# A change to a kernel

A Trainium2 kernel in raw Bass. Each change is traced through the code before it is run; then its result is given, and at the end why.

## The inputs

From the reference program:

~~~python
kernel_name = 'mk_xattn_ffn_d2_seqx_r8_188b6d'
~~~

The reference program's inputs, by name, type and shape:

~~~text
x: float32 [4, 256, 256]
itok_BxS_13_99985: int32 [4, 256]
ctx_2048: float32 [4, 256, 256]
L0_ffn_Wq: float32 [256, 256]
L0_ffn_Wk: float32 [256, 256]
L0_ffn_Wv: float32 [256, 256]
L0_ffn_Wo: float32 [256, 256]
L0_ffn_w_ln1: float32 [256]
L0_ffn_w_ln2: float32 [256]
L0_ffn_Wr: float32 [8, 256]
L0_ffn_Wg: float32 [8, 512, 256]
L0_ffn_Wu: float32 [8, 512, 256]
L0_ffn_Wd: float32 [8, 256, 512]
L1_xattn_w: float32 [256]
L1_xattn_u: float32 [256]
L1_ffn_w1: float32 [1024, 256]
L1_ffn_w2: float32 [256, 1024]
~~~

## The kernel

This version passes the check below. Parts that the changes do not touch are left out, as marked.

~~~python
import concourse.bass as bass
from concourse import mybir
from contextlib import ExitStack
def mixed_block_kernel(nc, x, ids, ctx_t, wqkv_t, wo_t, wr_t, wexp, ln1, ln2, decay, decay_row, bonus, w1_t, w2_t, out):
    F = mybir.dt.float32
    R = mybir.dt.float32r
    BF = mybir.dt.bfloat16
    I32 = mybir.dt.int32
    U32 = mybir.dt.uint32
    ALU = mybir.AluOpType
    ACT = mybir.ActivationFunctionType
    AX = mybir.AxisListType.X
    P = 128
    D = 256
    KC = D // P
    N = x.shape[0]
    NT = N // P
    B = 4
    S = N // B
    TB = S // P
    NE_A = ctx_t.shape[1]
    H = 16
    HD = D // H
    NE = wexp.shape[0]
    INTER = 512
    IC = INTER // P
    WE = wexp.shape[2]
# ... lines 28 to 31 left out
    EPS = 1e-5
    MAGIC = 12582912.0
    BIG = 1e30
    ctx = ExitStack()
    with ctx:
        base = ctx.enter_context(ExitStack())
        def sb(scope, name, shape, dt=F):
            return scope.enter_context(nc.sbuf_tensor(name, shape, dt))
# ... lines 40 to 46 left out
        wo = sb(base, "wo", [P, KC, D])
        wr = sb(base, "wr", [P, KC, NE])
        w1q = sb(base, "w1q", [P, KC, F1], BF)
        w2q = sb(base, "w2q", [P, FC, D], BF)
        ident = sb(base, "ident", [P, P])
        ident_b = sb(base, "ident_b", [P, P], BF)
        earlier = sb(base, "earlier", [P, P], BF)
# ... lines 54 to 73 left out
        neghalf = sb(base, "neghalf", [P, 1])
        stat6 = sb(base, "stat6", [P, 2, 6])
        mv = sb(base, "mv", [P, 5, NT, 2])
        rs = sb(base, "rs", [P, 5, NT])
        rs_tmp = sb(base, "rs_tmp", [P, 5, NT, 3])
        rs_qkv = sb(base, "rs_qkv", [P, NT])
        logit = sb(base, "logit", [P, NT, NE])
# ... lines 81 to 103 left out
        incl_i = sb(base, "incl_i", [P, NE], I32)
        slot_tok = sb(base, "slot_tok", [P, NSE], I32)
        wabs = sb(base, "wabs", [P, 2])
        wmean = sb(base, "wmean", [P, 2])
        wscale = sb(base, "wscale", [P, 2])
# ... lines 109 to 116 stand in the diff
        w2_raw = we_hi[:, WE + KC * F1:WE + KC * F1 + FC * D].bitcast(F)
        scope_a = ExitStack()
        ctx_hi = sb(scope_a, "ctx_hi", [P, KC, NE_A * D], R)
        ctx_lo = sb(scope_a, "ctx_lo", [P, KC, NE_A * D], R)
        a_h = sb(scope_a, "a_h", [P, 2, D])
        a_hi = sb(scope_a, "a_hi", [P, 2, KC, P], R)
        a_lo = sb(scope_a, "a_lo", [P, 2, KC, P], R)
        a_u = sb(scope_a, "a_u", [P, 2, D])
        a_sig = sb(scope_a, "a_sig", [P, 2, D])
        a_act = sb(scope_a, "a_act", [P, 2, D])
        a_acthi = sb(scope_a, "a_acthi", [P, 2, KC, P], R)
# ... lines 128 to 147 stand in the diff
        scope_q.close()
        scope_e = ExitStack()
        o_t = sb(scope_e, "o_t", [P, H // 4, S])
        h_tok = sb(scope_e, "h_tok", [P, 2, D])
        ho_t = sb(scope_e, "ho_t", [P, 2, KC, P])
        x2_n = sb(scope_e, "x2_n", [P, 2, D])
        x2_t = sb(scope_e, "x2_t", [P, 2, KC, P])
        scope_e.close()
        scope_b.close()
# ... lines 157 to 191 left out
        bank = [ctx.enter_context(nc.psum_tensor(f"bank{i}", [P, 512], F)) for i in range(8)]
        qk_dram = nc.dram_tensor("qk_dram", (B, 2, 2, D, S), F, kind="Internal").ap()
        xn_dram = nc.dram_tensor("xn_dram", (N, D), F, kind="Internal").ap()
# ... lines 195 to 200 left out
        in_expert = [sem(f"in_expert{i}") for i in range(RING)]
        split_done = sem("split_done")
# ... lines 203 to 206 left out
        stats_in = [sem(f"stats_in{i}") for i in range(5)]
        rstd_in = [sem(f"rstd_in{i}") for i in range(5)]
# ... lines 209 to 239 left out
        pack_in = [sem(f"pack_in{b}") for b in range(B)]
        pack_ones = sem("pack_ones")
        b_v = sem("b_v")
        b_vaug = sem("b_vaug")
        s_done = sem("s_done")
        max_done = sem("max_done")
        nm_tr = sem("nm_tr")
        nm_row = sem("nm_row")
        nm_in = [sem(f"nm_in{b}") for b in range(B)]
        st_done = sem("st_done")
        exp_done = sem("exp_done")
        mask_done = sem("mask_done")
        av_done = sem("av_done")
        o_copied = sem("o_copied")
        ep_ot = sem("ep_ot")
        ep_h = sem("ep_h")
        ep_ht = sem("ep_ht")
        ep_htc = sem("ep_htc")
        ep_wo = sem("ep_wo")
        ep_xn = sem("ep_xn")
        ep_xt = sem("ep_xt")
        ep_xtc = sem("ep_xtc")
        ep_lg = sem("ep_lg")
        ep_lgc = sem("ep_lgc")
        x12_in = sem("x12_in")
        xn_out = [sem(f"xn_out{i}") for i in range(2)]
# ... lines 266 to 307 left out
        d_gr = sem("d_gr")
        d_gtr = sem("d_gtr")
        d_gtc = sem("d_gtc")
        d_down = sem("d_down")
# ... lines 312 to 338 stand in the diff
        def values_of(b):
            return ctx_sb[:, :, b * S:(b + 1) * S]
        def keys_of(b):
            return bank[KEY_BANK[b]][:, :].rearrange("p (k t) -> p k t", k=KC)
        @block.sync
        def _(sp):
            xv = x.rearrange("(i p) d -> p i d", p=P)
            sp.dma_start(x_sb[:, 0:2, :], xv[:, 0:2, :]).then_inc(in_x[0], 16)
            sp.dma_start(ctx_sb[:, :, :], ctx_t.rearrange("(k p) e f -> p k (e f)", p=P)).then_inc(in_ctx, 16)
            sp.dma_start(ids_sb[:, :], ids).then_inc(in_small, 16)
            sp.dma_start(x_sb[:, 2:NT, :], xv[:, 2:NT, :]).then_inc(in_x[1], 16)
            for dst, src in ((ln1_sb, ln1), (ln2_row, ln2.to_broadcast([P, D])), (decay_sb, decay), (w_row, decay_row), (bonus_sb, bonus)):
                sp.dma_start(dst[:, :], src).then_inc(in_small, 16)
            sp.dma_start(wqkv[:, :, :], wqkv_t.rearrange("(k p) n -> p k n", p=P)).then_inc(in_attn_w, 16)
            sp.dma_start(wo[:, :, :], wo_t.rearrange("(k p) n -> p k n", p=P)).then_inc(in_attn_w, 16)
            sp.dma_start(wr[:, :, :], wr_t.rearrange("(k p) n -> p k n", p=P)).then_inc(in_attn_w, 16)
            sp.dma_start(w1_raw.rearrange("p (k n) -> p k n", k=KC), w1_t.rearrange("k p n -> p k n")).then_inc(in_ffn_w, 16)
            sp.dma_start(w2_raw.rearrange("p (k n) -> p k n", k=FC), w2_t.rearrange("k p n -> p k n")).then_inc(in_ffn_w, 16)
# ... lines 357 to 368 stand in the diff
                    for odd in range(2):
# ... lines 370 to 376 stand in the diff
                    sp.dma_start(qk_dram[b, qk].rearrange("l (k p) n -> p l k n", p=P),
                                 qk_parts[:, qk, :, :, :].bitcast(F)).then_inc(parts_out[b], 16)
            def store_max(b):
# ... lines 380 to 400 stand in the diff
                sp.wait_ge(m_y, done + 1)
                load_expert(e)
            for i in range(NT):
                sp.wait_ge(d_out, i + 1)
                sp.dma_start(out[i * P:(i + 1) * P, :], x_out[:, i % 2, :]).then_inc(out_done[i % 2], 16)
            for u in range(2):
                sp.wait_ge(out_done[u], 16 * (NT // 2))
        @block.gpsimd
        def _(pool):
            g = nc.gpsimd
            chain = [0]
            def link(ins):
                chain[0] += 1
                ins.then_inc(pool_chain, 1)
                pool.wait_ge(pool_chain, chain[0])
            def rsqrt(kind, i):
                pool.wait_ge(stats_in[kind], i + 1)
# ... lines 418 to 421 left out
            g.affine_select(out=ident[:, :], in_=ident[:, :], compare_op=ALU.not_equal, fill=1.0,
                            base=0, pattern=[[-1, P]], channel_multiplier=1).then_inc(consts, 1)
            for i in range(2):
                rsqrt(0, i).then_inc(rstd_in[0], 1)
# ... lines 426 to 432 left out
            for i in range(2, NT):
                rsqrt(0, i).then_inc(rstd_in[0], 1)
# ... lines 435 to 452 left out
            link(g.affine_select(out=causal[:, P:2 * P], in_=causal[:, P:2 * P], compare_op=ALU.is_ge,
                                 fill=-BIG, base=0, pattern=[[-1, P]], channel_multiplier=1))
            pool.sem_inc(consts, 1)
            g.memset(k_pack[0][:, :, :].bitcast(F), 1.0).then_inc(pack_ones, 1)
# ... lines 457 to 461 left out
            for i in range(NT):
                pool.wait_ge(a_y_in, i + 1)
                link(g.tensor_tensor(x_sb[:, i, :], x_sb[:, i, :], a_y[:, i % 2, 0, :], ALU.add))
                g.tensor_tensor(x_sb[:, i, :], x_sb[:, i, :], a_y[:, i % 2, 1, :], ALU.add).then_inc(a_x, 1)
                link(rsqrt(1, i))
                link(g.tensor_tensor(rs_tmp[:, 1, i, 1:2], rs[:, 1, i:i + 1], rs[:, 1, i:i + 1], ALU.mult))
                link(g.tensor_tensor(rs_tmp[:, 1, i, 1:2], rs_tmp[:, 1, i, 1:2], mv[:, 1, i, 1:2], ALU.mult))
                link(g.tensor_scalar(rs_tmp[:, 1, i, 1:2], rs_tmp[:, 1, i, 1:2], EPS, 1.0, ALU.add, ALU.mult))
                link(g.tensor_tensor(rs_tmp[:, 1, i, 2:3], rs_tmp[:, 1, i, 1:2], neghalf[:, :], ALU.pow))
                g.tensor_tensor(rs_qkv[:, i:i + 1], rs[:, 1, i:i + 1], rs_tmp[:, 1, i, 2:3], ALU.mult)\
# ... lines 472 to 478 stand in the diff
                r = e % RING
                hi = we_hi[:, r * WE:(r + 1) * WE]
                lo = we_lo[:, r * WE:(r + 1) * WE]
# ... lines 482 to 507 stand in the diff
            for s in range(NSLOT):
                if s >= 2:
                    pool.wait_ge(xg_in[s % 2], 16 * (s // 2))
                g.indirect_dma_start(xg[:, s, :], None, xn_dram,
                                     bass.IndirectOffsetOnAxis(slot_tok[:, s:s + 1], 0)).then_inc(xg_in[s % 2], 16)
            for e in range(RING, NE):
                split_expert(e)
            pool.wait_ge(stats_in[2], NT)
            for i in range(NT):
                g.tensor_tensor(x_sb[:, i, :], x_sb[:, i, :], res[:, i, :], ALU.add).then_inc(x12_in, 1)
# ... lines 518 to 520 left out
            def gather(i):
                if i >= YB:
                    pool.wait_ge(stats_in[3], i - YB + 1)
# ... lines 524 to 527 left out
            def c_times_v(b):
# ... lines 529 to 531 left out
                if b >= 2:
                    pool.wait_ge(c_ytr, TB * (b - 1))
                g.tensor_tensor(e_v[:, b % 2, :, :], e, values_of(b), ALU.mult).then_inc(c_ev, 1)
            def d_round(step):
                if step < NT:
                    pool.wait_ge(d_inv, step + 1)
                    g.tensor_scalar(q_h[:, step % 2, :], q_h[:, step % 2, :], q_inv[:, step, 0:1], MAGIC,
                                    ALU.mult, ALU.add).then_inc(d_hr, 1)
# ... lines 540 to 568 left out
        def _(act):
# ... lines 570 to 584 left out
            def a_shares2(i):
# ... lines 586 to 588 left out
                for e in range(2):
                    last = a.activation(a_y[:, i % 2, e, :], bank[2][:, e * D:(e + 1) * D], ACT.Copy,
                                        scale=emask[:, e, i:i + 1])
                last.then_inc(a_y01, 1)
            def b_turned(i):
                act.wait_ge(b_tr, i + 1)
                a.activation(h_t[:, :, i * P:(i + 1) * P], bank[6][:, 0:D].rearrange("p (k n) -> p k n", k=KC),
                             ACT.Copy).then_inc(b_ht, 1)
            def b_high(m):
# ... lines 598 to 601 left out
                a.activation(qk_parts[:, qk, 0, :, :], bank[7][:, :].rearrange("p (k n) -> p k n", k=KC),
                             ACT.Copy, scale=(HD ** -0.5 if qk == 0 else 1.0)).then_inc(b_hi, 1)
# ... lines 604 to 607 left out
            for i in range(NT + 4):
# ... lines 609 to 613 left out
                if i < NT:
# ... lines 615 to 617 left out
                    a.activation(a_acthi[:, i % 2, :, :].rearrange("p k n -> p (k n)"), bank[5][:, 0:D],
                                 ACT.Copy).then_inc(a_hi2_in, 1)
# ... lines 620 to 622 left out
                    a_first(i + 2)
                if i < NT:
                    a_shares2(i)
                if 2 <= i < NT + 2:
# ... lines 627 to 674 stand in the diff
                act.wait_ge(m_tr, s + 1)
                if not first:
                    act.wait_ge(m_u, s - 1)
                a.activation(xg_hi[:, u, :, :].rearrange("p k n -> p (k n)"), bank[0][:, 0:D],
                             ACT.Copy).then_inc(m_xhi, 1)
# ... lines 680 to 682 left out
            def m_ahigh(s, u):
                act.wait_ge(m_at, s + 1)
                a.activation(act_hi[:, u, :, :].rearrange("p k n -> p (k n)"), bank[5][:, :],
                             ACT.Copy).then_inc(m_ahi, 1)
            def m_result(s, u, first=False):
# ... lines 688 to 690 left out
                a.activation(y_sb[:, u, :], bank[6 + u][:, 0:D], ACT.Copy).then_inc(m_yc, 1)
# ... lines 692 to 755 left out
            def d_gelu_of(i):
# ... lines 757 to 759 left out
                for c in range(2):
                    act.wait_ge(d_up, 2 * i + c + 1)
                    a.activation(q_g[:, i % 3, c * 512:(c + 1) * 512], bank[2 + c][:, :], ACT.Gelu,
                                 scale=q_deq[:, i, 0:1]).then_inc(d_gelu, 1)
# ... lines 764 to 778 left out
        def _(dve):
            v = nc.vector
            chain = [0]
            def link(ins):
                chain[0] += 1
                ins.then_inc(dve_chain, 1)
                dve.wait_ge(dve_chain, chain[0])
# ... lines 786 to 858 left out
            def b_norm(i):
                dve.wait_ge(rstd_in[1], i + 1)
# ... lines 861 to 864 left out
            def b_low(m):
                qk = m % 2
                dve.wait_ge(b_hi, m + 1)
                v.scalar_tensor_tensor(qk_parts[:, qk, 1, :, :], bank[7][:, :].rearrange("p (k n) -> p k n", k=KC),
                                       HD ** -0.5 if qk == 0 else 1.0, qk_parts[:, qk, 0, :, :].bitcast(F),
                                       ALU.mult, ALU.subtract).then_inc(b_lo, 1)
            def quantise(step):
                j = step // 3
                raw, dst = ((w1_raw, w1q), (w2_raw, w2q))[j]
                if step % 3 == 0:
                    link(v.tensor_scalar(raw, raw, wscale[:, j:j + 1], MAGIC, ALU.mult, ALU.add))
                elif step % 3 == 1:
                    link(v.tensor_scalar(raw, raw, MAGIC + 1.0, MAGIC - 1.0, ALU.min, ALU.max))
                else:
                    last = v.tensor_scalar(dst[:, :, :].rearrange("p k n -> p (k n)"), raw, MAGIC, None, ALU.subtract)
                    if j == 1:
                        last.then_inc(w_quant, 1)
            def row_max(m):
                b, h = where(m)
# ... lines 884 to 893 stand in the diff
            a_low(0)
            a_low(1)
            for i in range(2, 4):
                stats(0, i, x_sb[:, i, :])
# ... lines 898 to 900 left out
            for i in range(NT + 4):
# ... lines 902 to 923 left out
                if i == 1:
                    dve.wait_ge(in_ffn_w, 32)
                    v.tensor_reduce(wabs[:, 0:1], w1_raw, AX, ALU.add, apply_absolute_value=True)
                    v.tensor_reduce(wabs[:, 1:2], w2_raw, AX, ALU.add, apply_absolute_value=True).then_inc(w_abs_in, 1)
# ... lines 928 to 931 left out
            def ep_norm(i):
                t = i % TB
                dve.wait_ge(ep_ot, i + 1)
                o = ep_banks(i)[0][:, :].rearrange("p (h c) -> p h c", h=H)
                link(v.reciprocal(rden[:, t, :], o[:, :, HD]))
                if i >= 2:
                    dve.wait_ge(ep_ht, i - 1)
                v.tensor_tensor(h_tok[:, t, :].rearrange("p (h d) -> p h d", h=H), o[:, :, 0:HD],
                                rden[:, t, :].unsqueeze(2).to_broadcast([P, H, HD]), ALU.mult).then_inc(ep_h, 1)
            def ep_add(i):
                dve.wait_ge(ep_wo, i + 1)
                link(v.tensor_tensor(res[:, i, :], ep_banks(i)[1][:, D:2 * D], res[:, i, :], ALU.add))
                link(v.bn_stats(stat6[:, i % 2, :], res[:, i, :]))
                v.bn_aggr(mv[:, 2, i, :], stat6[:, i % 2, :]).then_inc(stats_in[2], 1)
            def ep_rms(i):
                dve.wait_ge(rstd_in[2], i + 1)
                if i >= 2:
                    dve.wait_ge(ep_xt, i - 1)
                    dve.wait_ge(xn_out[i % 2], 16 * (i // 2))
                v.scalar_tensor_tensor(x2_n[:, i % 2, :], res[:, i, :], rs[:, 2, i:i + 1], ln2_row[:, :],
# ... lines 952 to 988 stand in the diff
                last = v.tensor_copy(sel_f[:, c, :], top8i[:, :, c])
            link(last)
            for c in range(2):
                last = v.tensor_tensor(onehot[:, c, :, :], iota_e[:, :, :],
                                       sel_f[:, c, :].unsqueeze(2).to_broadcast([P, NT, NE]), ALU.is_equal)
            link(last)
            v.tensor_tensor(picked[:, 0:NT, :], onehot[:, 0, :, :], onehot[:, 1, :, :], ALU.add).then_inc(picked_in, 1)
# ... lines 996 to 1016 left out
            for c in range(2):
# ... lines 1018 to 1021 left out
                v.tensor_tensor(slot_val[:, c, :, :], slot_eq[:, c, :, :],
                                tok_no[:, :].unsqueeze(2).to_broadcast([P, NT, NSE]), ALU.mult).then_inc(route_oh, 1)
# ... lines 1024 to 1100 left out
            def c_result(i):
                dve.wait_ge(c_guess, i + 1)
                r, low = c_rec[:, i % 2, :], c_low[:, i % 2, :]
# ... lines 1104 to 1161 left out
        def _(pe):
            t_ = nc.tensor
# ... lines 1164 to 1167 left out
            def transpose_d(dst, src, chunks=KC, idt=None):
                for k in range(chunks):
                    last = t_.transpose(dst[:, k * P:(k + 1) * P], src[:, k * P:(k + 1) * P],
                                        ident[:, :] if idt is None else idt)
                return last
# ... lines 1173 to 1207 left out
            def b_product(n):
# ... lines 1209 to 1214 left out
                pe.wait_ge(b_ht, TB * (b + 1))
                for m in range(KC):
                    for k in range(KC):
                        last = t_.matmul(bank[7][:, m * S:(m + 1) * S],
                                         wqkv[:, k, qk * D + m * P:qk * D + (m + 1) * P],
                                         h_t[:, k, b * S:(b + 1) * S], start=(k == 0), stop=(k == KC - 1))
                last.then_inc(b_qk, 1)
            def score_rows(m):
                b, h = where(m)
                if h == 0:
                    pe.wait_ge(pack_in[b], 192)
# ... lines 1226 to 1233 stand in the diff
                last.then_inc(s_done, 1)
            a_first(0)
            a_first(1)
            for c in range(2):
                a_upper(0, c)
            for i in range(NT + 4):
# ... lines 1240 to 1253 left out
                if i == 2:
                    pe.wait_ge(w_abs_in, 1)
                    pe.wait_ge(consts, 2)
                    t_.matmul(bank[7][:, 0:2], ones_f[:, :], wabs[:, :], start=True, stop=True).then_inc(w_tot, 1)
# ... lines 1258 to 1264 left out
                for m in heads[2:]:
                    score_rows(m)
            def v_proj(b):
                for t in range(TB):
                    for k in range(KC):
                        last = t_.matmul(bank[1][:, t * D:(t + 1) * D], h_t[:, k, b * S + t * P:b * S + (t + 1) * P],
                                         wqkv[:, k, 2 * D:3 * D], start=(k == 0), stop=(k == KC - 1))
                last.then_inc(b_v, 1)
# ... lines 1273 to 1363 stand in the diff
            for i in range(NT):
                reps = NT - i
                last = t_.matmul(bank[1][:, (i + 1) * NE:(NT + 1) * NE].rearrange("p (i e) -> p i e", i=reps),
                                 ones_b[:, :], picked[:, i:i + 1, :].to_broadcast([P, reps, NE]),
# ... lines 1368 to 1444 left out
            def c_keys(i):
                b, tt = i // TB, i % TB
                dst = keys_of(b)
# ... lines 1448 to 1454 left out
            def c_result(i):
# ... lines 1456 to 1462 left out
                for j, (st, now) in enumerate(((q_st, e_now), (p_st, e_v))):
                    for k in range(KC):
                        dst = bank[i % 2][:, (1 - j) * D + k * P:(1 - j) * D + (k + 1) * P]
# ... lines 1466 to 1519 left out
def kernel(**inputs):
# ... lines 1521 to 1525 left out
    P, D = 128, 256
    x = arr("x")
    wg, wu, wd = arr("L0_ffn_Wg"), arr("L0_ffn_Wu"), arr("L0_ffn_Wd")
    NE, INTER = wg.shape[0], wg.shape[1]
# ... lines 1530 to 1560 left out
~~~

## The check

Each version is built for the chip and then run in the instruction-level simulator with its race detector on. The run must end, and the outputs must be finite and agree with the reference within bounds. A version can fail by a data race, a semaphore race, a deadlock, NaN or inf, wrong values, a read of memory that it has not written, or a refusal by the build. The simulator fills memory that was never written with NaN and refuses most reads of bytes that still belong to an earlier tile.

## Change 1, to the kernel above

~~~diff
--- before.py
+++ after.py
@@ -109,8 +109,14 @@
         YB = 4
         yc = sb(base, "yc", [P, YB, 2, D])
         hc = sb(base, "hc", [P, 2, D])
+        RING = 3
+        scope_p = ExitStack()
+        ring_hi = sb(scope_p, "ring_hi", [P, RING * WE - H // 2 * S])
+        q_pack2 = sb(scope_p, "q_pack2", [P, H // 2, S], R)
+        ring_lo = sb(scope_p, "ring_lo", [P, RING * WE - H // 2 * S])
+        k_pack2 = sb(scope_p, "k_pack2", [P, H // 2, S], R)
+        scope_p.close()
         scope_w = ExitStack()
-        RING = 3
         we_hi = sb(scope_w, "we_hi", [P, RING * WE], R)
         we_lo = sb(scope_w, "we_lo", [P, RING * WE], R)
         w1_raw = we_hi[:, WE:WE + KC * F1].bitcast(F)
@@ -128,20 +134,23 @@
         a_actlo = sb(scope_a, "a_actlo", [P, 2, KC, P], R)
         a_y = sb(scope_a, "a_y", [P, 2, 2, D])
         scope_a.close()
-        CLEAR = 832
+        CLEAR = 832 - 4 * 3 * P
+        E_RING = 8
         scope_b = ExitStack()
         q_pack1 = sb(scope_b, "q_pack1", [P, H // 2, S], R)
         k_pack1 = sb(scope_b, "k_pack1", [P, H // 2, S], R)
-        E_sb = sb(scope_b, "E_sb", [P, 4, 3 * P])
+        E_sb = sb(scope_b, "E_sb", [P, E_RING, 3 * P])
         v_aug = sb(scope_b, "v_aug", [P, 2, TB, H, 2 * HD])
         junk = sb(scope_b, "junk", [P, 2, 3 * P], BF)
         negmax = sb(scope_b, "negmax", [P, 2, TB, H])
         negmax_t = sb(scope_b, "negmax_t", [H, S], R)
         rden = sb(scope_b, "rden", [P, 2, H])
-        clear = sb(scope_b, "clear", [P, CLEAR])
+        if CLEAR > 0:
+            clear = sb(scope_b, "clear", [P, CLEAR])
         q_pack0 = sb(scope_b, "q_pack0", [P, H // 2, S], R)
         k_pack0 = sb(scope_b, "k_pack0", [P, H // 2, S], R)
-        q_pack, k_pack = (q_pack0, q_pack1), (k_pack0, k_pack1)
+        q_pack = (q_pack0, q_pack1, q_pack2, q_pack0)
+        k_pack = (k_pack0, k_pack1, k_pack2, k_pack0)
         scope_q = ExitStack()
         qk_parts = sb(scope_q, "qk_parts", [P, 2, 2, KC, S], R)
         xn_b = sb(scope_q, "xn_b", [P, 2, D])
@@ -312,27 +321,38 @@
         d_out = sem("d_out")
         out_done = [sem(f"out_done{i}") for i in range(2)]
         block = ctx.enter_context(nc.Block())
-        NSTEP = B * H
-        S_FIRST, S_END = 3, 13
-        NM_STEP = 14
-        V_STEP = 11
+        NP = B * H // 2
+        HP = H // 2
+        ROWS = [[8, 9], [10], [11, 12], [13], [14, 15], [16], [17, 18], [19], [20, 21], [22], [23], [],
+                [24, 25], [26], [27, 28], [29], [30, 31]] + [[]] * (NP + HP - 17)
+        NM_AT = {5: 1, 11: 2, 17: 3}
         FIRST_HEADS = [0] * NT + [3, 6, 9, 12, H]
         W_PIECES = 4
-        AV_LAG = 3
-        EP_OT = [3, 5]
-        EP_HT = [6, 8]
-        EP_WO = [7, 9]
-        EP_XT = [11, 14]
-        EP_LG = [13, 15]
+        V_AT = 1
+        QUANT_AT = 2 * HP
+        SPLIT_AT = [2 * HP, 3 * HP]
+        EP_OT = [1, 2]
+        EP_HT = [2, 3]
+        EP_WO = [3, 4]
+        EP_RMS = [4, 5]
+        EP_XT = [5, 6]
+        EP_LG = [6, 7]
         def ep_banks(i):
             return (bank[2], bank[3]) if i == NT - 1 else (bank[0], bank[1])
-        def next_heads(h):
-            upto = [min(max(g - S_FIRST, 0) * H // (S_END - S_FIRST), H) for g in (h, h + 1)]
-            return range(*upto)
+        def x2_bank(i):
+            return ep_banks(i)[i % 2]
+        def row_banks(b):
+            return bank[0:2] if b == 0 else bank[2:4]
         def first_heads(i):
             return range(FIRST_HEADS[i], FIRST_HEADS[i + 1])
         def where(n):
             return n // H, n % H
+        def ep_tiles(m, at):
+            b, hp = m // HP, m % HP
+            return [(b - 1) * TB + t for t in range(TB) if b >= 1 and hp == at[t]]
+        def quad_at(m):
+            g = m // 2 - 1
+            return g if m % 2 == 0 and 0 <= g < NP // 2 else None
         KEY_BANK = [4, 5, 7, 3]
         EXP_BANK = [6, 2, 6, 2]
         G_LAG = 2
@@ -357,12 +377,12 @@
             def load_expert(e):
                 r = e % RING
                 sp.dma_start(we_lo[:, r * WE:(r + 1) * WE].bitcast(F), wexp[e]).then_inc(in_expert[r], 16)
-            for e in range(RING):
+            for e in range(RING - 1):
                 load_expert(e)
             def load_pack(b):
                 sp.wait_ge(parts_out[b], 32)
-                if b >= 2:
-                    sp.wait_ge(st_done, H * (b - 1))
+                if b == 3:
+                    sp.wait_ge(st_done, H)
                 else:
                     sp.wait_ge(pack_ones, b + 1)
                 for qk, pack, order in ((0, q_pack, (0, 1, 0)), (1, k_pack, (0, 0, 1))):
@@ -370,7 +390,7 @@
                         for c, part in enumerate(order):
                             r0 = 64 * odd + HD * c
                             src = qk_dram[b, qk, part].rearrange("(j o d) n -> o d j n", o=2, d=HD)[odd]
-                            sp.dma_start(pack[b % 2][r0:r0 + HD, :, :].bitcast(F), src).then_inc(pack_in[b], 16)
+                            sp.dma_start(pack[b][r0:r0 + HD, :, :].bitcast(F), src).then_inc(pack_in[b], 16)
             def store_parts(b):
                 for qk in range(2):
                     sp.wait_ge(b_lo, 2 * b + qk + 1)
@@ -380,21 +400,29 @@
                 sp.wait_ge(nm_row, b + 1)
                 for odd in range(2):
                     r0 = 64 * odd + 3 * HD
-                    sp.dma_start(q_pack[b % 2][r0:r0 + 1, :, :].bitcast(F), negmax_t[odd:H:2, :].bitcast(F)).then_inc(nm_in[b], 16)
+                    sp.dma_start(q_pack[b][r0:r0 + 1, :, :].bitcast(F), negmax_t[odd:H:2, :].bitcast(F)).then_inc(nm_in[b], 16)
+            def store_x2(i):
+                sp.wait_ge(ep_xn, i + 1)
+                sp.dma_start(xn_dram[i * P:(i + 1) * P, :], x2_n[:, i % 2, :]).then_inc(xn_out[i % 2], 16)
             store_parts(0)
             load_pack(0)
             for b in range(1, B):
                 store_parts(b)
             load_pack(1)
-            for b in range(B + 1):
-                if b < B:
-                    store_max(b)
-                if 1 <= b < B - 1:
-                    load_pack(b + 1)
-                for i in range((b - 1) * TB, b * TB):
-                    if i >= 0:
-                        sp.wait_ge(ep_xn, i + 1)
-                        sp.dma_start(xn_dram[i * P:(i + 1) * P, :], x2_n[:, i % 2, :]).then_inc(xn_out[i % 2], 16)
+            load_pack(2)
+            store_max(0)
+            store_max(1)
+            load_pack(3)
+            store_max(2)
+            for i in range(TB):
+                store_x2(i)
+            store_max(3)
+            for i in range(TB, 2 * TB):
+                store_x2(i)
+            sp.wait_ge(st_done, 3 * H)
+            load_expert(RING - 1)
+            for i in range(2 * TB, NT):
+                store_x2(i)
             sp.wait_ge(route_pos, 1)
             for e in range(RING, NE):
                 done = sp.value_load(incl_i[0:1, e - RING:e - RING + 1], min_val=0, max_val=NSLOT)
@@ -472,7 +500,8 @@
                     .then_inc(rstd_in[1], 1)
             pool.wait_ge(a_down, 2 * NT)
             pool.wait_ge(stats_in[1], NT)
-            g.memset(k_pack[1][:, :, :].bitcast(F), 1.0).then_inc(pack_ones, 1)
+            for i in range(1, 3):
+                g.memset(k_pack[i][:, :, :].bitcast(F), 1.0).then_inc(pack_ones, 1)
             for i in range(2):
                 g.memset(v_aug[:, i, :, :, :], 1.0).then_inc(pack_ones, 1)
             def split_expert(e):
@@ -482,26 +511,25 @@
                 pool.wait_ge(in_expert[r], 16 * (e // RING + 1))
                 link(g.tensor_scalar(hi, lo.bitcast(F), 1.0, 0.0, ALU.mult, ALU.add))
                 g.tensor_tensor(lo, lo.bitcast(F), hi.bitcast(F), ALU.subtract).then_inc(split_done, 1)
-            for n in range(NSTEP + H):
-                b, h = where(n)
-                if n < NSTEP:
-                    pool.wait_ge(exp_done, n + 1)
-                    diag = E_sb[:, n % 4, :]
-                    g.affine_select(out=diag[:, 0:P], in_=diag[:, 0:P], compare_op=ALU.is_ge, fill=0.0,
-                                    base=0, pattern=[[1, P]], channel_multiplier=-1)
-                    g.affine_select(out=diag[:, 2 * P:3 * P], in_=diag[:, 2 * P:3 * P], compare_op=ALU.is_ge,
-                                    fill=0.0, base=0, pattern=[[1, P]], channel_multiplier=-1)\
-                        .then_inc(mask_done, 1)
-                if b >= 1:
-                    for t in range(TB):
-                        if h == EP_WO[t] + 1:
-                            i = (b - 1) * TB + t
-                            pool.wait_ge(stats_in[2], i + 1)
-                            link(g.tensor_tensor(rs_tmp[:, 2, i, 1:2], mv[:, 2, i, 0:1], mv[:, 2, i, 0:1], ALU.mult))
-                            link(g.tensor_tensor(rs_tmp[:, 2, i, 1:2], rs_tmp[:, 2, i, 1:2], mv[:, 2, i, 1:2], ALU.add))
-                            link(g.tensor_scalar(rs_tmp[:, 2, i, 1:2], rs_tmp[:, 2, i, 1:2], EPS, 1.0, ALU.add, ALU.mult))
-                            g.tensor_tensor(rs[:, 2, i:i + 1], rs_tmp[:, 2, i, 1:2], neghalf[:, :], ALU.pow)\
-                                .then_inc(rstd_in[2], 1)
+            for m in range(NP + HP):
+                if m < NP:
+                    for n in (2 * m, 2 * m + 1):
+                        pool.wait_ge(exp_done, n + 1)
+                        diag = E_sb[:, n % E_RING, :]
+                        g.affine_select(out=diag[:, 0:P], in_=diag[:, 0:P], compare_op=ALU.is_ge, fill=0.0,
+                                        base=0, pattern=[[1, P]], channel_multiplier=-1)
+                        g.affine_select(out=diag[:, 2 * P:3 * P], in_=diag[:, 2 * P:3 * P], compare_op=ALU.is_ge,
+                                        fill=0.0, base=0, pattern=[[1, P]], channel_multiplier=-1)\
+                            .then_inc(mask_done, 1)
+                for i in ep_tiles(m, EP_WO):
+                    pool.wait_ge(stats_in[2], i + 1)
+                    link(g.tensor_tensor(rs_tmp[:, 2, i, 1:2], mv[:, 2, i, 0:1], mv[:, 2, i, 0:1], ALU.mult))
+                    link(g.tensor_tensor(rs_tmp[:, 2, i, 1:2], rs_tmp[:, 2, i, 1:2], mv[:, 2, i, 1:2], ALU.add))
+                    link(g.tensor_scalar(rs_tmp[:, 2, i, 1:2], rs_tmp[:, 2, i, 1:2], EPS, 1.0, ALU.add, ALU.mult))
+                    g.tensor_tensor(rs[:, 2, i:i + 1], rs_tmp[:, 2, i, 1:2], neghalf[:, :], ALU.pow)\
+                        .then_inc(rstd_in[2], 1)
+            pool.wait_ge(st_done, B * H)
+            split_expert(RING - 1)
             pool.wait_ge(route_tok, 1)
             for u in range(2):
                 pool.wait_ge(xn_out[u], 16 * (NT // 2))
@@ -627,48 +655,46 @@
                     b_turned(i - 2)
             def v_copy(b):
                 act.wait_ge(b_v, b + 1)
+                if b >= 2:
+                    act.wait_ge(av_done, H * (b - 1))
                 if b < 2:
-                    act.wait_ge(pack_ones, 4)
+                    act.wait_ge(pack_ones, 5)
                 a.activation(v_aug[:, b % 2, :, :, 0:HD],
                              bank[1][:, :].rearrange("p (t h d) -> p t h d", t=TB, h=H), ACT.Copy).then_inc(b_vaug, 1)
             def nm_copy(b):
                 act.wait_ge(nm_tr, b + 1)
                 if b >= 1:
                     act.wait_ge(nm_in[b - 1], 32)
-                a.activation(negmax_t[:, :], bank[1][0:H, 0:S], ACT.Copy, scale=-1.0).then_inc(nm_row, 1)
+                a.activation(negmax_t[:, :], row_banks(b)[0][0:H, 0:S], ACT.Copy, scale=-1.0).then_inc(nm_row, 1)
             v_copy(0)
             nm_copy(0)
             act.wait_ge(parts_out[B - 1], 32)
-            for n in range(NSTEP + H):
-                b, h = where(n)
-                if n < NSTEP:
-                    act.wait_ge(st_done, n + 1)
-                    if n >= 4:
-                        act.wait_ge(av_done, n - 3)
-                    a.activation(E_sb[:, n % 4, :], bank[4 + n % 2][:, 0:3 * P], ACT.Exp).then_inc(exp_done, 1)
-                m = n - AV_LAG
-                if 0 <= m < NSTEP and m % 4 == 3:
-                    gidx = m // 4
-                    act.wait_ge(av_done, m + 1)
+            for m in range(NP + HP):
+                b, hp = m // HP, m % HP
+                if m < NP:
+                    for n in (2 * m, 2 * m + 1):
+                        act.wait_ge(st_done, n + 1)
+                        if n >= E_RING:
+                            act.wait_ge(av_done, n - E_RING + 1)
+                        a.activation(E_sb[:, n % E_RING, :], bank[4 + n % 2][:, 0:3 * P], ACT.Exp).then_inc(exp_done, 1)
+                if m in NM_AT:
+                    nm_copy(NM_AT[m])
+                gidx = quad_at(m)
+                if gidx is not None:
+                    act.wait_ge(av_done, 4 * (gidx + 1))
                     if gidx >= 4:
                         act.wait_ge(ep_ot, TB * (gidx // 4))
                     a.activation(o_t[:, gidx % 4, :], bank[6 + gidx % 2][:, 0:S], ACT.Copy).then_inc(o_copied, 1)
-                if n < NSTEP and b + 1 < B:
-                    if h == V_STEP:
-                        v_copy(b + 1)
-                    if h == NM_STEP:
-                        nm_copy(b + 1)
-                if b >= 1:
-                    for t in range(TB):
-                        i = (b - 1) * TB + t
-                        if h == EP_HT[t]:
-                            act.wait_ge(ep_ht, i + 1)
-                            a.activation(ho_t[:, t, :, :], ep_banks(i)[1][:, 0:D].rearrange("p (k n) -> p k n", k=KC),
-                                         ACT.Copy).then_inc(ep_htc, 1)
-                        if h == EP_XT[t]:
-                            act.wait_ge(ep_xt, i + 1)
-                            a.activation(x2_t[:, t, :, :], ep_banks(i)[0][:, 0:D].rearrange("p (k n) -> p k n", k=KC),
-                                         ACT.Copy).then_inc(ep_xtc, 1)
+                if hp == V_AT and b + 1 < B:
+                    v_copy(b + 1)
+                for i in ep_tiles(m, EP_HT):
+                    act.wait_ge(ep_ht, i + 1)
+                    a.activation(ho_t[:, i % TB, :, :], ep_banks(i)[1][:, 0:D].rearrange("p (k n) -> p k n", k=KC),
+                                 ACT.Copy).then_inc(ep_htc, 1)
+                for i in ep_tiles(m, EP_XT):
+                    act.wait_ge(ep_xt, i + 1)
+                    a.activation(x2_t[:, i % TB, :, :], x2_bank(i)[:, 0:D].rearrange("p (k n) -> p k n", k=KC),
+                                 ACT.Copy).then_inc(ep_xtc, 1)
             act.wait_ge(gate_d, 1)
             a.activation(gate[:, 1, :], gate[:, 0, :], ACT.Exp).then_inc(gate_e, 1)
             def m_xhigh(s, u, first=False):
@@ -884,10 +910,12 @@
                 dve.wait_ge(s_done, m + 1)
                 if h == 0 and b >= 2:
                     dve.wait_ge(nm_tr, b - 1)
+                if h == 0 and b >= 1:
+                    dve.wait_ge(nm_row, b)
                 for t in range(TB):
                     keys = (t + 1) * P
                     last = v.tensor_tensor_reduce(
-                        out=junk[:, m % 2, t * P:t * P + keys], in0=bank[(2 if b >= 1 else 0) + h % 2][:, t * P:t * P + keys],
+                        out=junk[:, m % 2, t * P:t * P + keys], in0=row_banks(b)[h % 2][:, t * P:t * P + keys],
                         in1=causal[:, 2 * P - keys:2 * P], scale=1.0, scalar=-3e38, op0=ALU.add, op1=ALU.max,
                         accum_out=negmax[:, b % 2, t, h:h + 1])
                 last.then_inc(max_done, 1)
@@ -952,37 +980,35 @@
                                        ALU.mult, ALU.mult).then_inc(ep_xn, 1)
             def ep_top(i):
                 dve.wait_ge(ep_lg, i + 1)
-                link(v.tensor_copy(logit[:, i, :], ep_banks(i)[0][:, D:D + NE]))
+                link(v.tensor_copy(logit[:, i, :], x2_bank(i)[:, D:D + NE]))
                 link(v.max(top8[:, i, :], logit[:, i, :]))
                 v.max_index(top8i[:, i, :], top8[:, i, :], logit[:, i, :]).then_inc(ep_lgc, 1)
-            for n in range(NSTEP + H):
-                b, h = where(n)
-                if n < 6:
-                    quantise(n)
-                if 1 <= b <= RING and h < W_PIECES:
-                    e = b - 1
-                    if h == 0:
-                        dve.wait_ge(in_expert[e], 16)
-                    piece = slice(e * WE + h * WE // W_PIECES, e * WE + (h + 1) * WE // W_PIECES)
-                    link(v.tensor_copy(we_hi[:, piece], we_lo[:, piece].bitcast(F)))
-                    low = v.tensor_tensor(we_lo[:, piece], we_lo[:, piece].bitcast(F), we_hi[:, piece].bitcast(F),
-                                          ALU.subtract)
-                    if h == W_PIECES - 1:
-                        low.then_inc(split_done, 1)
-                if b >= 1:
-                    for t in range(TB):
-                        i = (b - 1) * TB + t
-                        if h == EP_OT[t]:
-                            ep_norm(i)
-                        if h == EP_WO[t]:
-                            ep_add(i)
-                        if h == EP_WO[t] + 3:
-                            ep_rms(i)
-                        if h == EP_LG[t]:
-                            ep_top(i)
-                if n < NSTEP and b + 1 < B:
-                    for j in next_heads(h):
-                        row_max((b + 1) * H + j)
+            def split_piece(e, j):
+                if j == 0:
+                    dve.wait_ge(in_expert[e], 16)
+                piece = slice(e * WE + j * WE // W_PIECES, e * WE + (j + 1) * WE // W_PIECES)
+                link(v.tensor_copy(we_hi[:, piece], we_lo[:, piece].bitcast(F)))
+                low = v.tensor_tensor(we_lo[:, piece], we_lo[:, piece].bitcast(F), we_hi[:, piece].bitcast(F),
+                                      ALU.subtract)
+                if j == W_PIECES - 1:
+                    low.then_inc(split_done, 1)
+            for m in range(NP + HP):
+                for r in ROWS[m]:
+                    for n in (2 * r, 2 * r + 1):
+                        row_max(n)
+                for i in ep_tiles(m, EP_OT):
+                    ep_norm(i)
+                for i in ep_tiles(m, EP_WO):
+                    ep_add(i)
+                for i in ep_tiles(m, EP_RMS):
+                    ep_rms(i)
+                for i in ep_tiles(m, EP_LG):
+                    ep_top(i)
+                if 0 <= m - QUANT_AT < 6:
+                    quantise(m - QUANT_AT)
+                for e, at in enumerate(SPLIT_AT):
+                    if 0 <= m - at < W_PIECES:
+                        split_piece(e, m - at)
             dve.wait_ge(ep_lgc, NT)
             v.tensor_tensor(gate[:, 0, :], top8[:, :, 1], top8[:, :, 0], ALU.subtract).then_inc(gate_d, 1)
             for c in range(2):
@@ -1226,8 +1252,8 @@
                 if m >= 2:
                     pe.wait_ge(max_done, m - 1)
                 r = slice(64 * (h % 2), 64 * (h % 2) + 3 * HD)
-                q, k = q_pack[b % 2], k_pack[b % 2]
-                dst = bank[(2 if b >= 1 else 0) + h % 2]
+                q, k = q_pack[b], k_pack[b]
+                dst = row_banks(b)[h % 2]
                 for t in range(TB):
                     last = t_.matmul(dst[:, t * P:t * P + (t + 1) * P], q[r, h // 2, t * P:(t + 1) * P],
                                      k[r, h // 2, 0:(t + 1) * P], start=True, stop=True)
@@ -1273,91 +1299,115 @@
             def max_rows(b):
                 pe.wait_ge(max_done, H * (b + 1))
                 for t in range(TB):
-                    last = t_.transpose(bank[1][0:H, t * P:(t + 1) * P], negmax[:, b % 2, t, :], ident[:, :])
+                    last = t_.transpose(row_banks(b)[0][0:H, t * P:(t + 1) * P], negmax[:, b % 2, t, :], ident[:, :])
                 last.then_inc(nm_tr, 1)
-            def score_cols(n):
-                b, h = where(n)
-                if h == 0:
+            def heads_of(r):
+                b, j = r // HP, r % HP
+                return b, j, [slice(64 * odd, 64 * odd + 3 * HD) for odd in range(2)]
+            def score_row_pair(r):
+                b, j, parts = heads_of(r)
+                if j == 0:
+                    pe.wait_ge(pack_in[b], 192)
+                    pe.wait_ge(nm_row, b)
+                pe.wait_ge(max_done, 2 * r)
+                q, k = q_pack[b], k_pack[b]
+                for t in range(TB):
+                    for odd in range(2):
+                        last = t_.matmul(bank[2 + odd][:, t * P:t * P + (t + 1) * P],
+                                         q[parts[odd], j, t * P:(t + 1) * P], k[parts[odd], j, 0:(t + 1) * P],
+                                         start=True, stop=True)
+                        if t == TB - 1:
+                            last.then_inc(s_done, 1)
+            def score_col_pair(r):
+                b, j, _ = heads_of(r)
+                if j == 0:
                     pe.wait_ge(nm_in[b], 32)
-                if n >= 2:
-                    pe.wait_ge(exp_done, n - 1)
-                r = slice(64 * (h % 2), 64 * (h % 2) + 3 * HD + 1)
-                q, k = q_pack[b % 2], k_pack[b % 2]
-                dst = bank[4 + n % 2]
-                t_.matmul(dst[:, 0:S], k[r, h // 2, 0:P], q[r, h // 2, :], start=True, stop=True)
-                t_.matmul(dst[:, S:S + P], k[r, h // 2, P:S], q[r, h // 2, P:S], start=True, stop=True)\
-                    .then_inc(st_done, 1)
-            def weighted_values(n):
-                b, h = where(n)
-                pe.wait_ge(mask_done, n + 1)
-                if h == 0:
+                if r >= 1:
+                    pe.wait_ge(exp_done, 2 * r)
+                q, k = q_pack[b], k_pack[b]
+                parts = [slice(64 * odd, 64 * odd + 3 * HD + 1) for odd in range(2)]
+                for odd in range(2):
+                    t_.matmul(bank[4 + odd][:, 0:S], k[parts[odd], j, 0:P], q[parts[odd], j, :], start=True, stop=True)
+                for odd in range(2):
+                    t_.matmul(bank[4 + odd][:, S:S + P], k[parts[odd], j, P:S], q[parts[odd], j, P:S],
+                              start=True, stop=True).then_inc(st_done, 1)
+            def weighted_values(g):
+                b = 4 * g // H
+                pe.wait_ge(mask_done, 4 * g + 4)
+                if g % 4 == 0:
                     pe.wait_ge(b_vaug, b + 1)
-                if n % 4 == 0 and n >= 8:
-                    pe.wait_ge(o_copied, n // 4 - 1)
-                r = slice(32 * (h % 4), 32 * (h % 4) + 32)
-                E = E_sb[:, n % 4, :]
-                dst = bank[6 + n // 4 % 2]
-                t_.matmul(dst[r, 0:S], v_aug[:, b % 2, 0, h, :], E[:, 0:S], start=True, stop=False)
-                t_.matmul(dst[r, P:S], v_aug[:, b % 2, 1, h, :], E[:, S:S + P], start=False, stop=True)\
-                    .then_inc(av_done, 1)
+                if g >= 2:
+                    pe.wait_ge(o_copied, g - 1)
+                dst = bank[6 + g % 2]
+                for half in range(TB):
+                    for n in range(4 * g, 4 * g + 4):
+                        h = n % H
+                        r = slice(32 * (n % 4), 32 * (n % 4) + 32)
+                        E = E_sb[:, n % E_RING, :]
+                        if half == 0:
+                            t_.matmul(dst[r, 0:S], v_aug[:, b % 2, 0, h, :], E[:, 0:S], start=True, stop=False)
+                        else:
+                            t_.matmul(dst[r, P:S], v_aug[:, b % 2, 1, h, :], E[:, S:S + P], start=False, stop=True)\
+                                .then_inc(av_done, 1)
             pe.wait_ge(b_lo, 2 * B)
             pe.wait_ge(max_done, H)
             v_proj(0)
+            max_rows(0)
             pe.wait_ge(b_vaug, 1)
-            max_rows(0)
-            for n in range(NSTEP + H):
-                b, h = where(n)
-                if n < NSTEP:
-                    score_cols(n)
-                if 0 <= n - AV_LAG < NSTEP:
-                    weighted_values(n - AV_LAG)
-                if b >= 1:
-                    for t in range(TB):
-                        i = (b - 1) * TB + t
-                        if h == EP_OT[t]:
-                            pe.wait_ge(o_copied, 4 * b)
-                            if 1 <= i < NT - 1:
-                                pe.wait_ge(ep_h, i)
-                            if 2 <= i < NT - 1:
-                                pe.wait_ge(ep_lgc, i if t == 0 else i - 1)
-                            for gr in range(H // 4):
-                                last = t_.transpose(ep_banks(i)[0][:, gr * P:(gr + 1) * P], o_t[:, gr, t * P:(t + 1) * P],
-                                                    ident[:, :])
-                            last.then_inc(ep_ot, 1)
-                        if h == EP_HT[t]:
-                            pe.wait_ge(ep_h, i + 1)
-                            if 1 <= i < NT - 1:
-                                pe.wait_ge(stats_in[2], i)
-                            pe.wait_ge(b_vaug, min(b + 1, B))
-                            pe.wait_ge(nm_row, min(b + 1, B))
-                            transpose_d(ep_banks(i)[1], h_tok[:, t, :]).then_inc(ep_ht, 1)
-                        if h == EP_WO[t]:
-                            pe.wait_ge(ep_htc, i + 1)
-                            for k in range(KC):
-                                last = t_.matmul(ep_banks(i)[1][:, D:2 * D], ho_t[:, t, k, :], wo[:, k, :],
-                                                 start=(k == 0), stop=(k == KC - 1))
-                            last.then_inc(ep_wo, 1)
-                        if h == EP_XT[t]:
-                            pe.wait_ge(ep_xn, i + 1)
-                            pe.wait_ge(ep_h, b * TB)
-                            if 1 <= i < NT - 1:
-                                pe.wait_ge(ep_lgc, i)
-                            transpose_d(ep_banks(i)[0], x2_n[:, i % 2, :]).then_inc(ep_xt, 1)
-                        if h == EP_LG[t]:
-                            pe.wait_ge(ep_xtc, i + 1)
-                            for k in range(KC):
-                                last = t_.matmul(ep_banks(i)[0][:, D:D + NE], x2_t[:, t, k, :], wr[:, k, :],
-                                                 start=(k == 0), stop=(k == KC - 1))
-                            last.then_inc(ep_lg, 1)
-                if n < NSTEP and b + 1 < B:
-                    for j in next_heads(h):
-                        score_rows((b + 1) * H + j)
-                    if h == V_STEP:
-                        pe.wait_ge(stats_in[2], TB * b)
-                        v_proj(b + 1)
-                    if h == NM_STEP:
-                        pe.wait_ge(b_vaug, b + 2)
-                        max_rows(b + 1)
+            for m in range(NP + HP):
+                b, hp = m // HP, m % HP
+                if m < NP:
+                    score_col_pair(m)
+                if m in NM_AT:
+                    max_rows(NM_AT[m])
+                for r in ROWS[m]:
+                    score_row_pair(r)
+                gidx = quad_at(m)
+                if gidx is not None:
+                    weighted_values(gidx)
+                if hp == V_AT and b + 1 < B:
+                    pe.wait_ge(b_vaug, b + 1)
+                    if b >= 2:
+                        pe.wait_ge(ep_lgc, TB * (b - 1))
+                    v_proj(b + 1)
+                for i in ep_tiles(m, EP_OT):
+                    t = i % TB
+                    pe.wait_ge(o_copied, 4 * b)
+                    if 1 <= i < NT - 1:
+                        pe.wait_ge(ep_h, i)
+                    if 2 <= i < NT - 1:
+                        pe.wait_ge(ep_lgc, i if t == 0 else i - 1)
+                    for gr in range(H // 4):
+                        last = t_.transpose(ep_banks(i)[0][:, gr * P:(gr + 1) * P], o_t[:, gr, t * P:(t + 1) * P],
+                                            ident[:, :])
+                    last.then_inc(ep_ot, 1)
+                for i in ep_tiles(m, EP_WO):
+                    t = i % TB
+                    pe.wait_ge(ep_htc, i + 1)
+                    for k in range(KC):
+                        last = t_.matmul(ep_banks(i)[1][:, D:2 * D], ho_t[:, t, k, :], wo[:, k, :],
+                                         start=(k == 0), stop=(k == KC - 1))
+                    last.then_inc(ep_wo, 1)
+                for i in ep_tiles(m, EP_HT):
+                    t = i % TB
+                    pe.wait_ge(ep_h, i + 1)
+                    if 1 <= i < NT - 1:
+                        pe.wait_ge(stats_in[2], i)
+                    pe.wait_ge(b_vaug, min(b + 2, B))
+                    transpose_d(ep_banks(i)[1], h_tok[:, t, :]).then_inc(ep_ht, 1)
+                for i in ep_tiles(m, EP_LG):
+                    t = i % TB
+                    pe.wait_ge(ep_xtc, i + 1)
+                    for k in range(KC):
+                        last = t_.matmul(x2_bank(i)[:, D:D + NE], x2_t[:, t, k, :], wr[:, k, :],
+                                         start=(k == 0), stop=(k == KC - 1))
+                    last.then_inc(ep_lg, 1)
+                for i in ep_tiles(m, EP_XT):
+                    t = i % TB
+                    pe.wait_ge(ep_xn, i + 1)
+                    pe.wait_ge(ep_h, b * TB)
+                    pe.wait_ge(stats_in[2], i + 1)
+                    transpose_d(x2_bank(i), x2_n[:, i % 2, :]).then_inc(ep_xt, 1)
             pe.wait_ge(picked_in, 1)
             flat = picked[:, :, :].rearrange("p i e -> p (i e)")
             t_.matmul(bank[1][:, 0:(NT + 1) * NE], earlier[:, :], flat, start=True, stop=False)
~~~

### Trace

1. Hunks in order.
- Allocation: `RING` moves up. `scope_p` lays `q_pack2` and `k_pack2` over the tails of `we_hi` and `we_lo`.
- `E_sb` goes from 4 to 8 slots and `clear` vanishes. The pack tuples become four entries, with batch 3 on pack 0.
- Schedule: 64 heads plus 16 become 32 pairs plus 8, with `ROWS`, `NM_AT`, `EP_*`, `x2_bank` and `row_banks`.
- SP: two experts are loaded first and expert 2 later; packs 1 and 2 load early, pack 3 after `st_done` 16.
- Pool: a third ones memset, pair masks and `split_expert(2)`.
- ACT: the `v_copy` waits, `nm_copy` from `row_banks`, and the pair loop.
- DVE: the `nm_row` wait, quantise at m=16..21, splits at 16..19 and 24..27.
- PE: paired scores, weighted values in quads, reordered epilogue.

2. Pack overlay. The pack size is 8*256=2048 words. With INTER 512, three expert matrices give 1024 words each, so WE=3072 and RING*WE=9216. `q_pack2` spans 7168..9216 of `we_hi`, inside slot 2. `w1_raw` and `w2_raw` span 3072..7168, as F1=1024 gives 2048 words each. They touch without overlapping. `ring_lo` starts at word 9216, so `k_pack2` has the same offsets in `we_lo`. Only slots 0 and 1 are loaded at first, 0..6144.

3. Does expert 2 overwrite a live pack? SP waits `st_done` 48 before `load_expert(RING - 1)`, so batch 2's rows and columns have been read. Pool writes the `hi` slot after `st_done` 64 and `in_expert[2]` 16. The raw tail at 6144..7168 is last read by quantise at m=21. DVE then does epilogue work that Pool awaits through `stats_in[2]`. The overlay is ordered.

4. Can `split_done` be met by the wrong increment? DVE increments for expert 1 at m=27, before `ep_add(5)` at m=28. Pool waits `stats_in[2]` 6 at m=28, and its own increment is after m=39. The count order stays 0, 1, 2.

5. Ones rows. `pack_ones` reaches 1, 2, 3 for the packs and 4, 5 for `v_aug`. `load_pack(2)` waits 3 and `v_copy` waits 5. The DMAs write 48 rows per half, leaving rows 48 and 112. `k_pack0` therefore keeps its ones for batch 3, and `store_max` supplies q's rows. `pack_in` is 12*16=192.

6. Layout of scope_b. It was 2048+2048+1536+2048+384+64+256+32+832=9248 words. Now `E_sb` is 3072 and the sum is 9952, without `clear`. `q_pack0` moves up 704 words, 2816 bytes, so it stays beyond scope_a. `v_aug` now lies 1536 words higher and may meet `a_y`; Pool's memset follows its own reads of `a_y`, `a_down` 2*NT and `stats_in[1]` NT. The sizes in left-out lines prevent a full space sum.

7. Row schedule. Pairs 8..15 run at m=0..4, 16..23 at m=5..10, 24..31 at m=12..16. `ROWS` has 17+23=40 entries. `max_rows(1)` at m=5 waits `max_done` 32, writes bank 2, and row 16 waits `nm_row` 2. DVE's first read of batch 2 waits `nm_row` 2 and `nm_tr` 1, so `negmax[0]` is free. Batches 2 and 3 repeat this at m=11 and m=17 with 48 and 64.

8. Do paired matmuls collide? Rows go to banks 2 and 3 after `max_done` 2r, columns to banks 4 and 5 after `exp_done` 2r. The even half signals while only the odd bank is still being written. Different row tiles therefore use different banks, as the Trainium skill's PSUM page demands.

9. Quad values open four groups in one bank. Does `start=True` of head 1 erase head 0's bits? The outputs are partitions 0..31, 32..63, 64..95, 96..127. The same page says the clearing covers only written quadrants, and groups in different quadrants are independent. The second half adds on columns P:S whose bits are set. g=0 at m=2 waits `mask_done` 4; g=15 at m=32 waits 64. Bank reuse waits `o_copied` g-1.

10. E ring. Head n=8 waits `av_done` 1, and head 0's last read is the first increment. At m=31, n=63 waits 56; g=13 at m=28 has given 56. For any m the need is 2m-6, and earlier PE trips have given at least 2m-4. No cycle arises.

11. SP order. `store_max(1)` needs m=5, `load_pack(3)` needs `st_done` 16 at m=7, `store_max(2)` needs m=11. Row 24 at m=12 finds pack 3 on its way. `store_x2(0)` and `(1)` fall at m=12, 13; `store_max(3)` needs m=17. `ep_rms(4)` at m=28 needs `xn_out[0]` 32, which `store_x2(2)` gives after m=20. Expert 2 needs `st_done` 48 at m=23. The last stores follow.

12. Bank 1 is shared by values and epilogue. `v_proj(2)` at m=9 waits `b_vaug` 2, and `HT(0)` at m=10 waits `b_vaug` 3. `v_proj(3)` at m=17 waits `ep_lgc` 2, so tile 1's logits have been read. `v_copy(2)` waits `av_done` 16, given at m=8; `v_copy(3)` waits 32, given at m=16.

13. Epilogue banks. Bank 0: OT(0), OT(1) after `ep_h` 1, XT(0) after `ep_h` 2, LG(0), then OT(2) after `ep_lgc` 2. Bank 1: HT(0), WO(0), HT(1) after `stats_in[2]` 1, WO(1), XT(1) after `stats_in[2]` 2, LG(1). HT(4) at m=26 is covered by OT(4)'s `ep_lgc` 4. Tile 7 has banks 2 and 3; their rows ended with `max_done` 64, and `nm_in[3]` proves bank 2's copy done. Its x2 bank is 3, behind `stats_in[2]` 8.

14. Could the epilogue wait in a circle? At m=11 PE issues WO(0) before HT(1), which needs DVE's add(0). At m=14 LG(0) precedes XT(1), whose `ep_xn` 2 comes from DVE m=13. Pool's tile 1 work is at m=12. ACT's g=4 copy at m=10 needs `ep_ot` 2, which PE issues in that trip without needing that copy. The chain advances.

15. Weighing: no printed place leaves an access open. The riskiest new access is bank 1's `v_proj(b + 1)` among epilogue tiles, closed by `pe.wait_ge(ep_lgc, TB * (b - 1))` and the `b_vaug` wait in HT. Next is the pack 2 overlay, closed by `sp.wait_ge(st_done, 3 * H)`. The remaining doubt is 2816 bytes of growth against an unseen total. A pass is the forecast.

Verdict before the run: it passes the check (chance of passing: 80 in 100).

### Result

The version passed the check. It also gave the right result on a Trainium2 chip.

## Why change 1 passed

A near version failed with a data race:

~~~text
PsumBankConflict: PSUM bank conflict (core 0): PE WRITE(bank1) and the earlier Activation READ(bank1) both use PSUM bank 1, partitions 0-31, and nothing orders them: the earlier instruction is Activation instruction #95 and engine PE is only synchronized with Activation instructions through #94.
Prior Instruction I-1256 : ACT Activation wait:S[b_v]>=3 out=[dt.float32@v_aug_set:[[2048, 128], [32, 32], [1, 16]]] in=[dt.float32@bank1_set:[[512, 128], [1, 512]], 0, 1, 0] func=ActivationFunctionType.Copy  update:S[b_vaug]++1
[cut]
~~~

From that version to this one:

~~~diff
--- before.py
+++ after.py
@@ -112,5 +112,5 @@
         RING = 3
         scope_p = ExitStack()
-        ring_hi = sb(scope_p, "ring_hi", [P, (RING - 1) * WE])
+        ring_hi = sb(scope_p, "ring_hi", [P, RING * WE - H // 2 * S])
         q_pack2 = sb(scope_p, "q_pack2", [P, H // 2, S], R)
         ring_lo = sb(scope_p, "ring_lo", [P, RING * WE - H // 2 * S])
@@ -656,4 +656,6 @@
             def v_copy(b):
                 act.wait_ge(b_v, b + 1)
+                if b >= 2:
+                    act.wait_ge(av_done, H * (b - 1))
                 if b < 2:
                     act.wait_ge(pack_ones, 5)
@@ -1365,6 +1367,6 @@
                     weighted_values(gidx)
                 if hp == V_AT and b + 1 < B:
-                    if b >= 1:
-                        pe.wait_ge(av_done, H * b)
+                    pe.wait_ge(b_vaug, b + 1)
+                    if b >= 2:
                         pe.wait_ge(ep_lgc, TB * (b - 1))
                     v_proj(b + 1)
@@ -1392,5 +1394,5 @@
                     if 1 <= i < NT - 1:
                         pe.wait_ge(stats_in[2], i)
-                    pe.wait_ge(b_vaug, min(b + 1, B))
+                    pe.wait_ge(b_vaug, min(b + 2, B))
                     transpose_d(ep_banks(i)[1], h_tok[:, t, :]).then_inc(ep_ht, 1)
                 for i in ep_tiles(m, EP_LG):
~~~

The riskiest access is bank 1, shared by the value projection and the epilogue. At m=9 (b=1, `V_AT = 1`) PE runs `v_proj(2)`. ACT's `v_copy(2)` then waits `b_v` 3, reads all of `bank[1]` and raises `b_vaug` to 3. At m=10, `EP_HT[0] = 2` makes PE transpose tile 0 into `ep_banks(0)[1]`, also bank 1. Here `pe.wait_ge(b_vaug, min(b + 2, B))` asks for min(3, 4) = 3, so the copy has finished.

The near version has `pe.wait_ge(b_vaug, min(b + 1, B))`, which gives 2 at b=1. `v_copy(1)` already meets that. Its message names the prior ACT read with `wait:S[b_v]>=3` and `update:S[b_vaug]++1`, which is `v_copy(2)`, and says PE is synchronized with ACT only through #94, one short of #95. The PE write is not named; it is likely this transpose, the next PE write to bank 1 in program order.

The deciding rule is in the message: two engines on one PSUM bank and the same partitions must be ordered. The Trainium skill's PSUM page agrees, and says hardware does not arbitrate such overlap but raises `PSUM_COLLISION`. Whether the near version would collide on a chip was not run.

The trace in hindsight. The forecast was right. Step 12 decided it: "`HT(0)` at m=10 waits `b_vaug` 3" recounts as min(1 + 2, 4) = 3, the exact value the near version lacked. Recounts agree: the part of `scope_b` ahead of `q_pack0` grows from 9248 to 9952 words, at m=31 head 63 waits `av_done` 56, and `ep_rms(4)` waits `xn_out[0]` 32. Steps 2 and 3 rested partly on left-out or inferred values: `F1`, `FC`, and `WE` taken as 3072. Step 6 could not form the whole space total; the clean build settles that doubt. The simulator pass closes the ordering doubts for the checker, and the chip run separately gave the right result.

To carry over. When a reschedule moves a projection into a PSUM bank ahead of another stage that writes the same bank, recount the later writer's semaphore value from the new order. It must cover the newest evacuation of the bank, not only the one before it, unless an earlier wait of that engine already covers it.
